# A change to a kernel

A Trainium2 kernel in Tile. Each change is traced through the code before it is run; then its result is given, and at the end why.

## The inputs

From the reference program:

~~~python
kernel_name = 'mk_adaln_ffn_d1_seqx_r2_f89b1b'
~~~

The reference program's inputs, by name, type and shape:

~~~text
x: float32 [8, 1024, 512]
cond_512: float32 [8, 256]
L0_cond_weight: float32 [512, 512]
L0_cond_bias: float32 [512]
L0_cond_affine_w: float32 [512, 256]
L0_cond_affine_b: float32 [512]
L0_ffn_router_w: float32 [64, 512]
L0_ffn_e_bias: float32 [64]
L0_ffn_gate_w: float32 [64, 512, 256]
L0_ffn_up_w: float32 [64, 512, 256]
L0_ffn_down_w: float32 [64, 256, 512]
L0_ffn_sh_gate_w: float32 [512, 1024]
L0_ffn_sh_up_w: float32 [512, 1024]
L0_ffn_sh_down_w: float32 [1024, 512]
~~~

## The kernel

This version passes the check below. Parts that the changes do not touch are left out, as marked.

~~~python
from contextlib import ExitStack
import numpy as np
import concourse.bacc as bacc
import concourse.bass as bass
import concourse.tile as tile
from concourse import mybir
from concourse._compat import with_exitstack
from concourse.bass_utils import run_bass_kernel_spmd
F32 = mybir.dt.float32
F32R = mybir.dt.float32r
I32 = mybir.dt.int32
AF = mybir.ActivationFunctionType
ALU = mybir.AluOpType
AX = mybir.AxisListType
ET = mybir.EngineType
PSUM = bass.MemoryType.PSUM
IOA = bass.IndirectOffsetOnAxis
P = 128
B, L, C = 8, 1024, 512
N = B * L
WD = 256
E, K, H, HS = 64, 8, 256, 1024
G, EPG, TG = 8, 8, 4
TT = 512
NT = N // TT
# ... lines 26 to 51 stand in the diff
    nc = tc.nc
    V, S, PE, GP, SP = nc.vector, nc.scalar, nc.tensor, nc.gpsimd, nc.sync
    def sub(o, a, b):
        V.tensor_tensor(o, a, b, ALU.subtract)
    def split(hi, lo, src):
        S.copy(hi, src)
        sub(lo, src, hi.bitcast(F32))
    y_d = nc.dram_tensor("y_d", [N + NTRASH, C], F32).ap()
    yT_d = nc.dram_tensor("yT_d", [NT, P, KC * TT], F32).ap()
    tab_d = nc.dram_tensor("tab_d", [P * NSB, 2], I32).ap()
    pp = ctx.enter_context(tc.tile_pool(name="pp", bufs=1, reuse_waits="tile"))
    cs = pp.tile([P, C_END], F32, name="cs")
    ident = cs[:, C_ID:C_ID + P]
    ones = cs[:, C_ONE:C_ONE + P]
    idr = pp.tile([P, P], F32R, name="idr")
    tokw = pp.tile([P, NSB, 2], I32, name="tokw")
    iexp = pp.tile([1, NE], I32, name="iexp")
# ... lines 69 to 75 stand in the diff
    hp = dctx.enter_context(tc.tile_pool(name="hp", bufs=2, reuse_waits="tile"))
    psg = dctx.enter_context(tc.tile_pool(name="psg", bufs=3, space=PSUM, reuse_waits="tile"))
    score = rp.tile([P, NB, E], F32, name="score")
    mask = rp.tile([P, E, NB], F32, name="mask")
    ebb = rp.tile([P, E], F32, name="ebb")
    guh, gul = {}, {}
    ys = {}
    hb = {}
    def gate_up(j, c):
        yh, yl = ys[j]
        pr = []
        for q in range(2):
            p_ = psg.tile([P, TT], F32, name="gu")
            n = 0
            for k in range(KC):
                for w_, y_ in ((guh[c], yh), (guh[c], yl), (gul[c], yh)):
                    PE.matmul(p_, lhsT=w_[:, q * KC + k], rhs=y_[k], start=n == 0, stop=n == 3 * KC - 1)
                    n += 1
            pr.append(p_)
        hb[j, c] = pr
    def hidden(j, c):
        pr = hb[j, c]
        h = hp.tile([P, TT], F32, name="h", bufs=1)
        hh = hp.tile([P, TT], F32R, name="hh")
        hl = hp.tile([P, TT], F32R, name="hl")
        S.activation(h, pr[0], AF.Silu)
        V.tensor_tensor(h, h, pr[1], ALU.mult)
        split(hh, hl, h)
        hb[j, c] = (hh, hl)
    gur = {}
    def fetch_gu(hc, stage, bufs):
        gur[hc] = stage.tile([P, 2 * KC, P], F32, name="gur", bufs=bufs)
        SP.dma_start(gur[hc], shgu[hc])
    def load_gu(hc):
        raw = gur.pop(hc)
        guh[hc] = sw_of(hc).tile([P, 2 * KC, P], F32R, name=f"guh{hc}")
        gul[hc] = sw_of(hc).tile([P, 2 * KC, P], F32R, name=f"gul{hc}")
        split(guh[hc], gul[hc], raw)
# ... lines 114 to 118 left out
    rank0 = rp.tile([P, NBC, G, G], F32, name="rank0")
    V.memset(rank0, 0.0)
    def route_mask(c):
        bs = slice(c * NBC, (c + 1) * NBC)
        sb = rp.tile([P, NBC, E], F32, name="sb")
        e1 = rp.tile([P, NBC, E], F32, name="e1")
        V.tensor_tensor(sb, score[:, bs], ebb.unsqueeze(1).to_broadcast([P, NBC, E]), ALU.add)
# ... lines 126 to 128 left out
        m1 = rp.tile([P, NG], F32, name="m1")
        m2 = rp.tile([P, NG], F32, name="m2")
        cn = rp.tile([P, NG], F32, name="cn")
        V.tensor_reduce(m1, s4, axis=AX.X, op=ALU.max)
        yield 1.3
        V.tensor_tensor(e4, s4, m1.unsqueeze(2).to_broadcast([P, NG, EPG]), ALU.is_equal)
        V.tensor_reduce(cn, e4, axis=AX.X, op=ALU.add)
        yield 1.3
        V.scalar_tensor_tensor(e4, e4, -BIG, s4, ALU.mult, ALU.add)
        V.tensor_reduce(m2, e4, axis=AX.X, op=ALU.max)
        yield 1.3
        V.tensor_scalar(cn, cn, 1.5, -BIG, ALU.is_lt, ALU.mult)
        V.tensor_tensor(cn, cn, m1, ALU.add)
        V.tensor_tensor(m2, m2, cn, ALU.max)
        V.tensor_tensor(m1, m1, m2, ALU.add)
        gs = m1.rearrange("p (b g) -> p b g", g=G)
        for g in range(G):
            if g:
                V.tensor_tensor(rank0[:, :, g, :g], gs[:, :, :g], gs[:, :, g:g + 1].to_broadcast([P, NBC, g]), ALU.is_ge)
            if g < G - 1:
                V.tensor_tensor(rank0[:, :, g, g + 1:], gs[:, :, g + 1:], gs[:, :, g:g + 1].to_broadcast([P, NBC, G - 1 - g]), ALU.is_gt)
            if g == 3:
                yield 0.8
        yield 0.8
        V.tensor_reduce(cn, rank0.rearrange("p b g j -> p (b g) j"), axis=AX.X, op=ALU.add)
        V.tensor_scalar(cn, cn, TG - 0.5, -BIG, ALU.is_gt, ALU.mult)
        yield 1
        V.tensor_tensor(s4, s4, cn.unsqueeze(2).to_broadcast([P, NG, EPG]), ALU.add)
        yield 0.7
        v8 = rp.tile([P, NBC, 8], F32, name="v8")
        for b in range(NBC):
            V.max(v8[:, b], sb[:, b])
            V.match_replace(e1[:, b], v8[:, b], sb[:, b], -2.0 * BIG)
            if b == NBC // 2:
                yield 1.2
        yield 1.2
        V.tensor_scalar(mask[:, :, bs].rearrange("p e b -> p b e"), e1, -1.5 * BIG, None, ALU.is_lt)
        yield 0.7
    with ExitStack() as actx:
        wa = actx.enter_context(tc.tile_pool(name="wa", bufs=1, reuse_waits="tile"))
        xa = actx.enter_context(tc.tile_pool(name="xa", bufs=2, reuse_waits="tile"))
        psa = actx.enter_context(tc.tile_pool(name="psa", bufs=1, space=PSUM, reuse_waits="tile"))
        xs, xhl, st = {}, {}, {}
        af = xa.tile([P, 2, C], F32, name="af", tag="yf")
        SP.dma_start(af, affT.rearrange("(k p) o -> p k o", p=P))
        cd = wa.tile([P, 2, B], F32, name="cd")
        S.dma_start(cd, condT.rearrange("(k p) b -> p k b", p=P))
        vc = wa.tile([P, 2, KC], F32, name="vc")
        S.dma_start(vc, vecs)
        wr = xa.tile([P, KC, C], F32, name="wr", tag="yf")
        wv = wT.rearrange("(k p) o -> k p o", p=P)
        def load_x(j):
            xs[j] = [xa.tile([P, TT], F32, name="xr", bufs=6) for _ in range(KC)]
            for k in range(KC):
                SP.dma_start(xs[j][k], xT[j, :, k * TT:(k + 1) * TT])
        xs[0] = [xa.tile([P, TT], F32, name="xr", bufs=6) for _ in range(KC)]
        for k in range(KC):
            SP.dma_start(wr[:, k], wv[k])
            S.dma_start(xs[0][k], xT[0, :, k * TT:(k + 1) * TT])
# ... lines 188 to 199 left out
        def styles():
            ps0 = []
            for m in range(KC):
                tag = "py" if m < KC - 1 else "psm"
                ps0.append(psa.tile([P, B], F32, name="ps0", tag=tag, bufs=3 if m < KC - 1 else 1))
# ... lines 205 to 220 left out
        def demodulation():
# ... lines 222 to 231 left out
            V.tensor_scalar(t0, t0, -0.5, 1.5, ALU.mult, ALU.add)
            V.tensor_tensor(dc, dc, t0, ALU.mult)
        z = xa.tile([P, C], F32, name="z", tag="yt")
        V.memset(z, 0.0)
        for r in range(NTRASH // P):
            SP.dma_start(y_d[N + r * P:N + (r + 1) * P], z)
            SP.dma_start(out[N + r * P:N + (r + 1) * P], z)
        def split_x(j, k):
# ... lines 240 to 242 left out
            h = xa.tile([P, TT], F32R, name="xh", bufs=6)
            l = xa.tile([P, TT], F32R, name="xl", bufs=6)
            S.activation(h, xs[j][k], AF.Copy, scale=sty[:, k, b:b + 1])
            V.scalar_tensor_tensor(l, xs[j][k], sty[:, k, b:b + 1], h.bitcast(F32), ALU.mult, ALU.subtract)
            xhl[j][0].append(h)
            xhl[j][1].append(l)
        pys = {}
        def cond(j, m, each=lambda k: None):
# ... lines 251 to 254 left out
            yh.append(yp.tile([P, TT], F32R, name="yh"))
            yl.append(yp.tile([P, TT], F32R, name="yl"))
            py = psa.tile([P, TT], F32, name="py", bufs=3)
            n = 0
            for k in range(KC):
                for w_, x_ in ((wh, hs), (wh, ls), (wl, hs)):
                    PE.matmul(py, lhsT=w_[:, k, m * P:(m + 1) * P], rhs=x_[k], start=n == 0, stop=n == 3 * KC - 1)
# ... lines 262 to 264 left out
        def cond_out(j, m):
            b = j * TT // L
            yf, yh, yl = st[j]
            py = pys.pop((j, m))
            S.activation(yf[:, m], py, AF.Identity, bias=vc[:, 0, m:m + 1], scale=dc[:, m, b:b + 1])
            V.tensor_scalar(yf[:, m], yf[:, m], 256.0, -256.0, ALU.min, ALU.max)
            S.copy(yh[m], yf[:, m])
        def cond_lo(j, m):
            yf, yh, yl = st[j]
            sub(yl[m], yf[:, m], yh[m].bitcast(F32))
            rows(j, m)
            if j < NT - 1:
                SP.dma_start(yT_d[j, :, m * TT:(m + 1) * TT], yf[:, m])
        lts = {}
        def logits(j):
# ... lines 280 to 282 left out
            for k in range(KC):
                for y_ in (yh, yl):
                    PE.matmul(plt, lhsT=rhl[:, k].rearrange("p a e -> p (a e)"), rhs=y_[k], start=n == 0, stop=n == 2 * KC - 1)
                    n += 1
            lts[j] = xa.tile([P, TT], F32, name="lt")
            S.copy(lts[j], plt)
        yts = {}
        def rows(j, m):
# ... lines 291 to 294 left out
            if m == KC - 1:
                for q in range(4):
                    SP.dma_start(
                        y_d[j * TT:(j + 1) * TT, q * P:(q + 1) * P].rearrange("(t a) c -> a t c", a=32),
                        yt[32 * q:32 * q + 32].rearrange("p t m b -> p t (m b)"),
                    )
        def scores(j):
            plg = psa.tile([P, 4, 2, E], F32, name="psm")
            for s in range(4):
                PE.transpose(plg[:, s].rearrange("p a e -> p (a e)"), lts[j][:, s * P:(s + 1) * P], ident)
            lg = xa.tile([P, 4, E], F32, name="lg")
            S.copy(lg, plg[:, :, 0])
            V.tensor_tensor(lg, lg, plg[:, :, 1], ALU.add)
            S.activation(score[:, 4 * j:4 * j + 4], lg, AF.Sigmoid)
            del st[j]
            del lts[j]
        with tc.manual_schedule(engines={ET.PE, ET.Activation, ET.DVE}):
            styles()
            for j in range(NT):
# ... lines 314 to 318 left out
                for m in range(KC):
                    if j == 0 and m == 0:
                        cond(0, 0, demod_sum)
                        cond(0, 1)
                        demodulation()
                    elif j or m > 1:
                        cond(j, m)
# ... lines 326 to 334 left out
                if j == 0:
                    V.tensor_copy(idr, ident)
                    split(rhl[:, :, 0], rhl[:, :, 1], rr)
                if j in GUA:
                    load_gu(GUA.index(j))
            cond_lo(NT - 1, KC - 1)
            ys[NT - 1] = st[NT - 1][1:]
            gate_up(NT - 1, 0)
            scores(NT - 2)
# ... lines 344 to 497 stand in the diff
        psb = bctx.enter_context(tc.tile_pool(name="psb", bufs=1, space=PSUM, reuse_waits="tile"))
        sbt = rctx.enter_context(tc.tile_pool(name="sbt", bufs=1, side="right", reuse_waits="tile"))
        psr = rctx.enter_context(tc.tile_pool(name="psr", bufs=1, space=PSUM, side="right", reuse_waits="tile"))
        dnh, dnl = {}, {}
        def fetch_dn(hc):
            gur["d", hc] = xb.tile([P, C], F32, name="dnr", tag="gur")
            SP.dma_start(gur["d", hc], shdn[hc * P:(hc + 1) * P])
        def load_dn(hc):
            raw = gur.pop(("d", hc))
            dnh[hc] = pools["swb"].tile([P, C], F32R, name=f"dnh{hc}")
            dnl[hc] = pools["swb"].tile([P, C], F32R, name=f"dnl{hc}")
            split(dnh[hc], dnl[hc], raw)
        def route_slots():
            for c in range(NB // NBC):
                for cost in route_mask(c):
                    yield cost
            rt = sbt.tile([P, E], F32, name="rt")
            for a in range(0, E, 16):
# ... lines 516 to 595 stand in the diff
            for i, a in enumerate(range(0, E, 8)):
                sc = rp.tile([P, 8, NB], F32, name="sc", tag="sb")
                scf = sc.rearrange("p e b -> p (e b)")
                mk = mask[:, a:a + 8]
                V.tensor_tensor_scan(scf, ones[:, 0:1].to_broadcast([P, 8 * NB]), mk.rearrange("p e b -> p (e b)"), last, ALU.mult, ALU.add)
                V.tensor_copy(car[:, i:i + 1], scf[:, 8 * NB - 1:])
                last = car[:, i:i + 1]
# ... lines 603 to 613 stand in the diff
                bl = slice(c * 8, (c + 1) * 8)
                mv = mask[:, :, bl].rearrange("p e b -> p b e")
                p8 = sbt.tile([P, 8, 8], F32, name="p8")
                for b in range(8):
                    V.max(p8[:, b], mv[:, b])
                yield 1.1
                w8 = sbt.tile([P, 8, 8], F32, name="w8")
                for k in range(K):
                    q = rp.tile([P, 8, E], F32, name="q", tag="e1")
                    V.tensor_tensor(q, mv, p8[:, :, k:k + 1].to_broadcast([P, 8, E]), ALU.is_equal)
                    V.tensor_tensor(q, q, score[:, bl], ALU.mult)
                    V.tensor_reduce(w8[:, :, k:k + 1], q, axis=AX.X, op=ALU.add)
                    yield 1.9
                ws = sbt.tile([P, 8], F32, name="ws")
                V.tensor_reduce(ws, w8, axis=AX.X, op=ALU.add)
                V.tensor_scalar(ws, ws, 1.0e-20, None, ALU.add)
                V.reciprocal(ws, ws)
                tw = twa[:, c]
                V.tensor_tensor(tw[:, :, :, 1].bitcast(F32), w8, ws.unsqueeze(2).to_broadcast([P, 8, 8]), ALU.mult)
                GP.iota(tw[:, :, :, 0], pattern=[[P, 8], [0, 8]], base=c * 8 * P, channel_multiplier=1)
                V.tensor_scalar(p8, p8, -1.0, None, ALU.add)
                si = sbt.tile([P, 8, 8], I32, name="si")
                lo = sbt.tile([P, 8, 8], I32, name="lo")
                yield 1.7
                rr_ = sbt.tile([P, 8, 8], F32, name="rr_")
                r1 = sbt.tile([P, 8, 8], F32, name="r1")
                r2 = sbt.tile([P, 8, 8], F32, name="r2")
# ... lines 641 to 647 stand in the diff
                    V.tensor_scalar(o_, rr_, gp[:, b:b + 1], gs[:, b:b + 1], ALU.is_ge, ALU.mult)
                    if b < TBITS - 1:
                        V.tensor_tensor(r1, r1, r2, ALU.max)
                V.tensor_scalar(si, si, 7, None, ALU.logical_shift_right)
                V.tensor_tensor(si, si, r1, ALU.add)
                V.scalar_tensor_tensor(ad, lo, float(NSB), si, ALU.mult, ALU.add)
                yield 1.8
                for b in range(8):
                    for k in range(K):
                        i_ = GP.indirect_dma_start(tab_d, IOA(ad[:, b, k:k + 1], 0), tw[:, b, k], None)
                        i_ = getattr(i_, "ins", i_)
                        if c or b or k:
                            tc.declare_no_dep(i_, group="slots", reason="each slot is written once")
                        tc.add_to_no_dep_group("slots", i_)
                    yield 0
# ... lines 663 to 669 stand in the diff
        def fetch_y(j, k):
            gur["y", j, k] = xb.tile([P, TT], F32, name="yr", tag="gur")
            SP.dma_start(gur["y", j, k], yT_d[j, :, k * TT:(k + 1) * TT])
        def load_y(j, k):
            yh, yl = ys.setdefault(j, ([], []))
            yh.append(yp.tile([P, TT], F32R, name="yh"))
            yl.append(yp.tile([P, TT], F32R, name="yl"))
            split(yh[k], yl[k], gur.pop(("y", j, k)))
        acc = {}
        def down(j, c):
            hh, hl = hb.pop((j, c))
            if c == 0:
                acc[j] = [psb.tile([P, C], F32, name=f"po{s}") for s in range(4)]
            for s in range(4):
                ts = slice(s * P, (s + 1) * P)
                for n, (h_, w_) in enumerate(((hh, dnh), (hh, dnl), (hl, dnh))):
                    PE.matmul(acc[j][s], lhsT=h_[:, ts], rhs=w_[c], start=c == 0 and n == 0, stop=c == HC - 1 and n == 2)
        xn = {}
        def fetch_res(j):
            for s in range(4):
                r = j * TT + s * P
                xn[s] = xb.tile([P, C], F32, name="xn", bufs=4)
                SP.dma_start(xn[s], x[r:r + P])
        def finish(j):
            for s in range(4):
                r = j * TT + s * P
# ... lines 696 to 702 stand in the diff
            def fetch(f, g, *a):
                f(*a)
                todo.append((g, a))
            fetch(fetch_dn, load_dn, 0)
            for i, (j, c) in enumerate(steps):
                nxt = steps[i + HC][0] if i + HC < len(steps) else None
                if i:
                    gate_up(j, c)
                now, todo[:] = todo[:], []
                if c == HC - 1:
                    for g, a in now:
# ... lines 714 to 716 left out
                if c < HC - 1:
                    for g, a in now:
                        g(*a)
                if i == len(steps) - 3:
                    assert next(rgen, None) is None
                    rctx.close()
                    c0 = cctx.enter_context(tc.tile_pool(name="c0", bufs=1, side="right", reuse_waits="tile"))
                    psc0 = cctx.enter_context(tc.tile_pool(name="psc0", bufs=1, space=PSUM, side="right", reuse_waits="tile"))
                    allot(c0, kinds, FIRST)
                    allot(psc0, pkinds, dict(pt=1))
# ... lines 727 to 735 stand in the diff
                        finish(steps[i - 1][0])
                if i + 1 < HC:
                    fetch(fetch_dn, load_dn, i + 1)
                if i + len(GUA) < HC:
                    fetch(lambda hc: fetch_gu(hc, xb, 2), load_gu, i + len(GUA))
                if nxt is not None and c >= 4:
                    for k in ((0,), (1,), (2, 3), ())[c - 4]:
                        fetch(fetch_y, load_y, nxt, k)
# ... lines 744 to 752 stand in the diff
    dctx.close()
# ... lines 754 to 772 stand in the diff
)
def _layout(i):
    f = {k: np.asarray(v) for k, v in i.items()}
    a = {}
    x2 = f["x"].reshape(N, C)
    a["x"] = x2
    a["xT"] = x2.reshape(NT, TT, KC, P).transpose(0, 3, 2, 1).reshape(NT, P, KC * TT)
    a["condT"] = f["cond_512"].T
    a["wT"] = f["L0_cond_weight"].T
    a["vecs"] = np.stack([f["L0_cond_bias"].reshape(KC, P).T, f["L0_cond_affine_b"].reshape(KC, P).T], 1)
# ... lines 783 to 785 left out
    gu_ = lambda w: w.reshape(E, KC, 4, 32, H).transpose(0, 1, 3, 2, 4).reshape(E, P, KC * H)
    dn_ = f["L0_ffn_down_w"].reshape(E, 2, P, C).transpose(0, 2, 1, 3).reshape(E, P, 2 * C)
    a["wexp"] = np.concatenate([gu_(f["L0_ffn_gate_w"]), gu_(f["L0_ffn_up_w"]), dn_], 2)
    gu = np.stack([f["L0_ffn_sh_gate_w"], f["L0_ffn_sh_up_w"]], 0)
# ... lines 790 to 792 left out
    return {k: np.ascontiguousarray(v) for k, v in a.items()}
def kernel(**inputs):
# ... lines 795 to 797 left out
    for name, shape in _SHAPES.items():
        assert arrays[name].shape == shape, (name, arrays[name].shape)
        args.append(nc.dram_tensor(f"in_{name}", shape, F32, kind="ExternalInput").ap())
    out = nc.dram_tensor("out_0", (N + NTRASH, C), F32, kind="ExternalOutput").ap()
# ... lines 802 to 804 left out
    return r.results[0]["out_0"][:N].reshape(B, L, C)
~~~

## The check

Each version is built for the chip and then run in the instruction-level simulator with its race detector on. The run must end, and the outputs must be finite and agree with the reference within bounds. A version can fail by a data race, a semaphore race, a deadlock, NaN or inf, wrong values, a read of memory that it has not written, or a refusal by the build. The simulator fills memory that was never written with NaN and refuses most reads of bytes that still belong to an earlier tile. Tile gives a tile its slot at its first write; tiles of one tag take their slots in the order in which the code first writes them, while other ready work may be reordered; a deadlock over slots is found when the kernel is built.

## Change 1, to the kernel above

~~~diff
--- before.py
+++ after.py
@@ -26,26 +26,28 @@
 NB = N // P
 KC = C // P
 HC = HS // P
-IT = 256
-NU = N * K // IT
-NX = E // 2
-NSB = (NU + NX) * 2
+QT = 512
+NU = N * K // QT
+NX = E // 4
+NSB = (NU + NX) * 4
 NH = E
-NF = NU - NH // 2
-NE = NH + NF + NX
-NTRASH = 2 * P
-TBITS = 5
+NP = E
+NF = NU - NH // 4 - NP // 2
+NE = NH + NP + NF + NX
+NTRASH = 4 * P
+TBITS = 4
 GROUPS = [(b, 1 << b) for b in range(TBITS - 1, -1, -1)] + [(TBITS, 1)]
 BIG = 1.0e30
 C_ID, C_TRI, C_CUM, C_ONE, C_IOTA = 0, 128, 256, 320, 448
-C_END = C_IOTA + NH + NF + 16
+C_GRP = C_IOTA + NH + NP + NF
+C_END = C_GRP + 8
 def _consts():
     c = np.zeros((P, C_END), np.float32)
     c[:, C_ID:C_ID + P] = np.eye(P)
     c[:, C_TRI:C_TRI + P] = np.triu(np.ones((P, P)), 1)
     c[:E, C_CUM:C_CUM + E] = np.triu(np.ones((E, E)))
     c[:, C_ONE:C_ONE + P] = 1.0
-    c[:, C_IOTA:C_END] = np.concatenate([np.arange(NH), NH + 2 * np.arange(NF), 2 * np.arange(16)])[None, :]
+    c[:, C_IOTA:C_END] = np.concatenate([np.arange(NH), NH + 2 * np.arange(NP), NH + 2 * NP + 4 * np.arange(NF), 4 * np.arange(8)])[None, :]
     return c
 @with_exitstack
 def body(ctx, tc, xT, x, condT, wT, vecs, affT, rwT, ebias, wexp, shgu, shdn, cst, out):
@@ -69,7 +71,7 @@
     tbit = pp.tile([P, 8], I32, name="tbit")
     dctx = ExitStack()
     rctx, cctx = ExitStack(), ExitStack()
-    FIRST = dict(xgm=6, wgm=2, wdm=3, dh=1, dl=1, gh=1, gl=1, xh=1, xl=1)
+    FIRST = dict(xg=2, wg=2, wd=2, gh=1, gl=1, xh=1, xl=1)
     sw = rctx.enter_context(tc.tile_pool(name="sw", bufs=1, side="right", reuse_waits="tile"))
     rp = rctx.enter_context(tc.tile_pool(name="rp", bufs=1, side="right", reuse_waits="tile"))
     yp = dctx.enter_context(tc.tile_pool(name="yp", bufs=6, reuse_waits="tile"))
@@ -344,154 +346,192 @@
             hidden(NT - 1, 0)
             logits(NT - 1)
             scores(NT - 1)
-    wg = {"main": [None] * 2, "tail": [None] * 2}
-    wd = {"main": [None] * 3, "tail": [None] * 3}
-    xg = {"main": [None] * 6, "tail": [None] * 4}
-    gh, gl, xh, xl, dh, dl, hh, hl = ([None] * 3 for _ in range(8))
-    pt, pg, pu, po, hf = ([None] * 2 for _ in range(5))
-    oc = [None] * 4
+    wg, wd, xg, gh, gl, xh, xl, dh, dl, hh, hl, hf, oc, pt, po = ([None] * 2 for _ in range(15))
+    pg = [None] * 4
     kinds = [
-        (wg["main"], [P, 2048], F32, "wgm"), (wd["main"], [P, 1024], F32, "wdm"), (xg["main"], [P, C], F32R, "xgm"),
-        (gh, [P, 2048], F32R, "gh"), (gl, [P, 2048], F32R, "gl"), (xh, [P, KC, IT], F32R, "xh"), (xl, [P, KC, IT], F32R, "xl"),
-        (dh, [P, 1024], F32R, "dh"), (dl, [P, 1024], F32R, "dl"), (hh, [P, 2, IT], F32R, "hh"), (hl, [P, 2, IT], F32R, "hl"),
-        (hf, [P, 2, IT], F32, "hf"), (oc, [P, C], F32, "oc"),
-        (wg["tail"], [P, 2048], F32, "wgt"), (wd["tail"], [P, 1024], F32, "wdt"), (xg["tail"], [P, C], F32R, "xgt"),
+        (wg, [P, 2048], F32, "wg"), (wd, [P, 1024], F32, "wd"), (xg, [P, 4, C], F32R, "xg"),
+        (gh, [P, 2048], F32R, "gh"), (gl, [P, 2048], F32R, "gl"), (xh, [P, KC, QT], F32R, "xh"), (xl, [P, KC, QT], F32R, "xl"),
+        (dh, [P, 1024], F32R, "dh"), (dl, [P, 1024], F32R, "dl"), (hh, [P, 2, QT], F32R, "hh"), (hl, [P, 2, QT], F32R, "hl"),
+        (hf, [P, QT], F32, "hf"), (oc, [P, 4, C], F32, "oc"),
     ]
-    pkinds = [
-        (pt, [P, KC, P], F32R, "pt"), (pg, [P, 2, IT], F32, "pg"), (pu, [P, 2, IT], F32, "pu"), (po, [P, C], F32, "po"),
-    ]
+    pkinds = [(pt, [P, KC, P], F32R, "pt"), (pg, [P, QT], F32, "pg"), (po, [P, C], F32, "po")]
     def allot(pool, kinds, most):
         for lst, shape, dt, name in kinds:
             for q in range(min(len(lst), most.get(name, len(lst)) if most else len(lst))):
                 if lst[q] is None and (not most or name in most):
                     lst[q] = pool.tile(shape, dt, name=f"{name}{q}")
     held = {}
+    bank = [0]
+    def next_pg():
+        bank[0] += 1
+        return pg[bank[0] % 4]
     class Unit:
-        def __init__(self, unit, block, nb, rings, seq, turn, a, b):
-            self.unit, self.block, self.nb, self.t = unit, block, nb, rings
-            self.seq, self.turn, self.a, self.b = seq, turn, a, b
-            self.q = seq % 2
-            self.loaded, self.ready = "", False
-        def x(self, s):
-            r = xg[self.t]
-            return r[(2 * self.turn + s) % len(r)]
-    def load(u, when=None, parts="gdx"):
-        u.loaded += parts
+        def __init__(self, unit, block, nb, q):
+            self.unit, self.block, self.nb, self.q = unit, block, nb, q % 2
+            self.loaded, self.ready = False, False
+    def load(u, when=None):
+        u.loaded = True
         e = SP.value_load(iexp[0:1, u.unit:u.unit + 1], min_val=0, max_val=E - 1)
-        for a, ws in enumerate((wg[u.t], wd[u.t])):
-            if "gd"[a] not in parts:
-                continue
-            q = u.turn % len(ws)
-            src = wexp[bass.ds(e, 1), :, 2048 * a:2048 + 1024 * a].rearrange("a p f -> p (a f)")
-            c, had = when, held.pop((u.t, a, q), None)
-            if when is None:
-                c = None if had is None else e != had
-                held[u.t, a, q] = e
+        had = held.pop(u.q, None)
+        c = when
+        if when is None:
+            c = None if had is None else e != had
+            held[u.q] = e
+        for dst, lo, n in ((wg[u.q], 0, 2048), (wd[u.q], 2048, 1024)):
+            src = wexp[bass.ds(e, 1), :, lo:lo + n].rearrange("a p f -> p (a f)")
             if c is None:
-                SP.dma_start(ws[q], src)
+                SP.dma_start(dst, src)
             else:
-                SP.dma_start(ws[q], src, cond=c)
-        for s in range(u.nb if "x" in parts else 0):
-            GP.indirect_dma_start(u.x(s).bitcast(F32), None, y_d, IOA(tokw[:, u.block + s, 0:1], 0))
-    def prep_x(u, s, p_):
+                SP.dma_start(dst, src, cond=c)
+        for s in range(u.nb):
+            GP.indirect_dma_start(xg[u.q][:, s].bitcast(F32), None, y_d, IOA(tokw[:, u.block + s, 0:1], 0))
+    def turn_x(u, s):
         for k in range(KC):
-            PE.transpose(p_[:, k], u.x(s)[:, k * P:(k + 1) * P], idr)
+            PE.transpose(pt[s % 2][:, k], xg[u.q][:, s, k * P:(k + 1) * P], idr)
+    def prep_x(u, s):
+        p_ = pt[s % 2]
         sl = slice(s * P, (s + 1) * P)
-        S.copy(xh[u.a][:, :, sl], p_.bitcast(F32))
-        sub(xl[u.a][:, :, sl], p_.bitcast(F32), xh[u.a][:, :, sl].bitcast(F32))
-    def prep_w(u):
-        w_, h_, l_ = wg[u.t][u.turn % 2], gh[u.a], gl[u.a]
-        for c in range(0, 2048, 1024):
-            split(h_[:, c:c + 1024], l_[:, c:c + 1024], w_[:, c:c + 1024])
-    def gate_up_c(u, between):
-        h, g_, u_ = hf[u.q], pg[u.q], pu[u.q]
-        if u.nb == 1:
-            n = 0
-            for k in range(KC):
-                for x_, w_ in ((xh, gh), (xl, gh), (xh, gl)):
-                    wv = w_[u.a].rearrange("p (o k h) -> p k o h", o=2, k=KC)
-                    PE.matmul(g_, lhsT=x_[u.a][:, k, :P], rhs=wv[:, k], start=n == 0, stop=n == 3 * KC - 1)
-                    n += 1
-                if k == 1:
-                    between()
-            split(dh[u.b], dl[u.b], wd[u.t][u.turn % 3])
-            S.activation(h[:, 0], g_[:, 0], AF.Silu)
-            V.tensor_tensor(h[:, 0], h[:, 0], g_[:, 1], ALU.mult)
-            return
-        for o, p_ in ((0, g_), (1024, u_)):
+        S.copy(xh[u.q][:, :, sl], p_.bitcast(F32))
+        sub(xl[u.q][:, :, sl], p_.bitcast(F32), xh[u.q][:, :, sl].bitcast(F32))
+    def prep_w(u, c):
+        sl = slice(c * 1024, (c + 1) * 1024)
+        split(gh[u.q][:, sl], gl[u.q][:, sl], wg[u.q][:, sl])
+    def prep_d(u):
+        split(dh[u.q], dl[u.q], wd[u.q])
+    def part(u, o, m, out):
+        n, w = 0, u.nb * P
+        for k in range(KC):
+            c = 1024 * o + k * H + m * P
+            for w_, x_ in ((gh, xh), (gh, xl), (gl, xh)):
+                PE.matmul(out, lhsT=w_[u.q][:, c:c + P], rhs=x_[u.q][:, k, :w], start=n == 0, stop=n == 3 * KC - 1)
+                n += 1
+    def half(u, i, out):
+        n = 0
+        for k in (0, 1) if i == 0 else (2, 3):
+            for x_, w_ in ((xh, gh), (xl, gh), (xh, gl)):
+                wv = w_[u.q].rearrange("p (o k h) -> p k o h", o=2, k=KC)
+                PE.matmul(out.rearrange("p (o h) -> p o h", o=2), lhsT=x_[u.q][:, k, :P], rhs=wv[:, k], start=n == 0 and i == 0, stop=n == 5 and i == 1)
+                n += 1
+    def gate_up_c(u):
+        if u.nb == 4:
             for m in range(2):
-                n = 0
-                for k in range(KC):
-                    c = o + k * H + m * P
-                    for w_, x_ in ((gh, xh), (gh, xl), (gl, xh)):
-                        PE.matmul(p_[:, m], lhsT=w_[u.a][:, c:c + P], rhs=x_[u.a][:, k], start=n == 0, stop=n == 3 * KC - 1)
-                        n += 1
-            if o == 0:
-                between()
-        split(dh[u.b], dl[u.b], wd[u.t][u.turn % 3])
-        S.activation(h, g_, AF.Silu)
-        V.tensor_tensor(h, h, u_, ALU.mult)
-        split(hh[u.b], hl[u.b], h)
+                g_, u_ = next_pg(), next_pg()
+                h = hf[m]
+                part(u, 0, m, g_)
+                yield None
+                part(u, 1, m, u_)
+                def first(g_=g_, u_=u_, h=h):
+                    S.activation(h, g_, AF.Silu)
+                    V.tensor_tensor(h, h, u_, ALU.mult)
+                def second(h=h, m=m):
+                    split(hh[u.q][:, m], hl[u.q][:, m], h)
+                yield first, second
+        elif u.nb == 2:
+            g_, u_ = next_pg(), next_pg()
+            h = hf[u.q]
+            for o, p_ in ((0, g_), (1, u_)):
+                for m in range(2):
+                    part(u, o, m, p_[:, m * 256:(m + 1) * 256])
+                    if o == 0 and m == 1:
+                        yield lambda: S.activation(h, g_, AF.Silu), lambda: None
+                    elif m == 0:
+                        yield None
+            def second():
+                o_ = [a[u.q][:, :, :256] for a in (hh, hl)]
+                split(*o_, h.rearrange("p (m s) -> p m s", m=2))
+            yield lambda: V.tensor_tensor(h, h, u_, ALU.mult), second
+        else:
+            p_ = next_pg()
+            h = hf[u.q]
+            half(u, 0, p_)
+            yield None
+            half(u, 1, p_)
+            def first():
+                S.activation(h[:, :256], p_[:, :256], AF.Silu)
+                V.tensor_tensor(h[:, :256], h[:, :256], p_[:, 256:], ALU.mult)
+            yield first, lambda: None
     def turn_h(u):
-        h, p_ = hf[u.q], pu[u.q]
+        p_ = next_pg()
         for m in range(2):
-            PE.transpose(p_[:, m, :P], h[:, 0, m * P:(m + 1) * P], ident)
-        split(hh[u.b][:, :, :P], hl[u.b][:, :, :P], p_[:, :, :P])
+            PE.transpose(p_[:, m * P:(m + 1) * P], hf[u.q][:, m * P:(m + 1) * P], ident)
+        split(hh[u.q][:, :, :P], hl[u.q][:, :, :P], p_[:, :2 * P].rearrange("p (m s) -> p m s", m=2))
     def down_c(u):
-        prev = None
+        prev = []
         for s in range(u.nb):
-            p_ = po[(u.seq + s) % 2]
+            p_ = po[s % 2]
             n = 0
             for k in range(2):
                 for h_, w_ in ((hh, dh), (hh, dl), (hl, dh)):
-                    PE.matmul(p_, lhsT=h_[u.b][:, k, s * P:(s + 1) * P], rhs=w_[u.b][:, k * C:(k + 1) * C], start=n == 0, stop=n == 5)
+                    PE.matmul(p_, lhsT=h_[u.q][:, k, s * P:(s + 1) * P], rhs=w_[u.q][:, k * C:(k + 1) * C], start=n == 0, stop=n == 5)
                     n += 1
-            ob = oc[(2 * u.seq + s) % 4]
-            wgt = tokw[:, u.block + s, 1:2].bitcast(F32)
-            S.mul(ob, p_, wgt)
-            i_ = GP.indirect_dma_start(out, IOA(tokw[:, u.block + s, 0:1], 0), ob, None, compute_op=ALU.add)
+            S.mul(oc[u.q][:, s], p_, tokw[:, u.block + s, 1:2].bitcast(F32))
+            i_ = GP.indirect_dma_start(out, IOA(tokw[:, u.block + s, 0:1], 0), oc[u.q][:, s], None, compute_op=ALU.add)
             i_ = getattr(i_, "ins", i_)
-            if s:
-                tc.declare_no_dep(i_, prev, reason="an item's rows differ")
-            prev = i_
+            for p in prev:
+                tc.declare_no_dep(i_, p, reason="a unit's rows differ")
+            prev.append(i_)
     def step(j, units):
         last = units[j - 1] if j >= 1 else None
-        def between():
-            if last is not None and last.nb == 1:
+        cur = units[j] if 0 <= j < len(units) else None
+        nxt = units[j + 1] if 0 <= j + 1 < len(units) else None
+        for u in units[max(j + 1, 0):j + 3]:
+            if not u.loaded:
+                load(u)
+        todo = []
+        if nxt is not None and not nxt.ready:
+            todo = list(range(nxt.nb))
+        turned = last is None or last.nb > 1
+        turns, w = len(todo), 0
+        def turn_more(n):
+            got = [todo.pop(0) for _ in range(min(n, len(todo)))]
+            for s in got:
+                turn_x(nxt, s)
+            return got
+        ask = 1 if cur is None or cur.nb > 1 else 2
+        for i, after in enumerate(gate_up_c(cur) if cur is not None else ()):
+            got = turn_more(ask)
+            if not turned:
                 turn_h(last)
-        for u in units[max(j + 1, 0):j + 3]:
-            rest = "".join(q for q in "gdx" if q not in u.loaded)
-            if rest:
-                load(u, None, rest)
-        if 0 <= j + 1 < len(units) and not units[j + 1].ready:
-            for s in range(units[j + 1].nb):
-                prep_x(units[j + 1], s, pt[(units[j + 1].seq + s) % 2])
-            prep_w(units[j + 1])
-        if 0 <= j < len(units):
-            gate_up_c(units[j], between)
-        else:
-            between()
+                turned = True
+            if after is None:
+                for s in got:
+                    prep_x(nxt, s)
+                if i == 2:
+                    prep_d(cur)
+                continue
+            after[0]()
+            for s in got:
+                prep_x(nxt, s)
+            after[1]()
+            if cur.nb == 1:
+                prep_d(cur)
+            if nxt is not None and not nxt.ready:
+                for c in range(w, w + 1 if cur.nb > 1 else 2):
+                    prep_w(nxt, c)
+                w += 1
+        while todo:
+            for s in turn_more(2):
+                prep_x(nxt, s)
+        if cur is None and nxt is not None and not nxt.ready:
+            for c in range(2):
+                prep_w(nxt, c)
+        if not turned:
+            turn_h(last)
         if last is not None:
             down_c(last)
-    units, nh, nf = [], 0, 0
-    for i in range(NH + NF):
-        if i % 9 in (6, 8):
-            units.append(Unit(nh, nh, 1, "tail", i, nh, i % 3, i % 3))
-            nh += 1
-        else:
-            units.append(Unit(NH + nf, NH + 2 * nf, 2, "main", i, nf, i % 3, i % 3))
-            nf += 1
-    groups, r, turn = {}, 0, 0
-    for n, (b, size) in enumerate(GROUPS):
-        j = 9 * (9 + 4 * n) + 2
-        fa = [q for q in range(3) if q != (j + 1) % 3]
-        fb = [q for q in range(3) if q != j % 3]
-        groups[j] = (b, [
-            Unit(NH + NF + r + q, 2 * (NU + r + q), 2, "tail", j + 1 + q, turn + q, fa[q % 2], fb[q % 2])
-            for q in range(size)
-        ])
+    units, count = [], [0, 0, 0]
+    for i in range(NH + NP + NF):
+        kind = (2, 0, 1, 2, 0, 1, 2, 0, 1, 2, 0, 1, 2)[i % 13]
+        n = count[kind]
+        count[kind] += 1
+        units.append((
+            lambda: Unit(n, n, 1, i), lambda: Unit(NH + n, NH + 2 * n, 2, i), lambda: Unit(NH + NP + n, NH + 2 * NP + 4 * n, 4, i),
+        )[kind]())
+    assert count == [NH, NP, NF]
+    groups, r = [], 0
+    for b, size in GROUPS:
+        groups.append((b, [Unit(NH + NP + NF + r + q, 4 * (NU + r + q), 4, q) for q in range(size)]))
         r += size
-        turn += size
     with ExitStack() as bctx:
         pools["swb"] = bctx.enter_context(tc.tile_pool(name="swb", bufs=1, reuse_waits="tile"))
         xb = bctx.enter_context(tc.tile_pool(name="xb", bufs=2, reuse_waits="tile"))
@@ -516,80 +556,92 @@
                 V.tensor_reduce(rt[:, a:a + 16], mask[:, a:a + 16], axis=AX.X, op=ALU.add)
                 yield 1.1
             ps = psr.tile([P, 512], F32, name="ps")
-            ecnt = sbt.tile([E, 8], F32, name="ecnt")
+            ecnt = sbt.tile([E, 12], F32, name="ecnt")
             eci = sbt.tile([E, 4], I32, name="eci")
             PE.matmul(ps[:E, 0:1], lhsT=rt, rhs=ones[:, 0:1], start=True, stop=True)
             V.tensor_scalar(ecnt[:, 0:1], ps[:E, 0:1], float(P - 1), None, ALU.add)
             V.tensor_copy(eci[:, 0:1], ecnt[:, 0:1])
             V.tensor_scalar(eci[:, 0:1], eci[:, 0:1], 7, None, ALU.logical_shift_right)
-            V.tensor_scalar(eci[:, 1:2], eci[:, 0:1], 1, None, ALU.logical_shift_right)
-            V.tensor_scalar(eci[:, 2:3], eci[:, 0:1], 1, None, ALU.bitwise_and)
-            V.tensor_copy(ecnt[:, 1:3], eci[:, 1:3])
-            yield 1.5
-            PE.matmul(ps[:E, 1:3], lhsT=cs[:E, C_CUM:C_CUM + E], rhs=ecnt[:, 1:3], start=True, stop=True)
-            PE.matmul(ps[:, 3:5], lhsT=ones[:E], rhs=ecnt[:, 1:3], start=True, stop=True)
-            V.tensor_copy(ecnt[:, 3:5], ps[:E, 1:3])
-            ti = sbt.tile([P, 4], I32, name="ti")
+            V.tensor_scalar(eci[:, 1:2], eci[:, 0:1], 2, None, ALU.logical_shift_right)
+            V.tensor_scalar(eci[:, 2:3], eci[:, 0:1], 1, 1, ALU.logical_shift_right, ALU.bitwise_and)
+            V.tensor_scalar(eci[:, 3:4], eci[:, 0:1], 1, None, ALU.bitwise_and)
+            V.tensor_copy(ecnt[:, 1:4], eci[:, 1:4])
+            yield 1.7
+            PE.matmul(ps[:E, 1:4], lhsT=cs[:E, C_CUM:C_CUM + E], rhs=ecnt[:, 1:4], start=True, stop=True)
+            PE.matmul(ps[:, 4:7], lhsT=ones[:E], rhs=ecnt[:, 1:4], start=True, stop=True)
+            ti = sbt.tile([P, 8], I32, name="ti")
             tf = sbt.tile([P, 4], F32, name="tf")
             tb = sbt.tile([P, 2, 8], I32, name="tb")
             gp = sbt.tile([P, 8], F32, name="gp")
             gs = sbt.tile([P, 8], F32, name="gs")
-            V.tensor_scalar(ti[:, 0:1], ps[:, 4:5], 1.0, None, ALU.add)
+            V.tensor_scalar(ti[:, 0:1], ps[:, 6:7], 1.0, None, ALU.add)
             V.tensor_scalar(ti[:, 1:2], ti[:, 0:1], 1, None, ALU.logical_shift_right)
             V.tensor_copy(tf[:, 0:1], ti[:, 1:2])
-            V.tensor_scalar(ti[:, 2:3], ps[:, 3:4], tf[:, 0:1], float(-NU), ALU.add, ALU.add)
-            V.tensor_scalar(tbit[:, TBITS:TBITS + 1], ti[:, 2:3], TBITS, None, ALU.logical_shift_right)
-            V.tensor_tensor(ti[:, 3:4], ti[:, 2:3], tbit[:, TBITS:TBITS + 1], ALU.subtract)
-            yield 1.2
+            V.tensor_scalar(ti[:, 2:3], ps[:, 5:6], tf[:, 0:1], 1.0, ALU.add, ALU.add)
+            V.tensor_scalar(ti[:, 3:4], ti[:, 2:3], 1, None, ALU.logical_shift_right)
+            V.tensor_copy(tf[:, 1:2], ti[:, 3:4])
+            V.tensor_scalar(ti[:, 4:5], ps[:, 4:5], tf[:, 1:2], float(-NU), ALU.add, ALU.add)
+            V.tensor_scalar(tbit[:, TBITS:TBITS + 1], ti[:, 4:5], TBITS, None, ALU.logical_shift_right)
+            V.tensor_tensor(ti[:, 5:6], ti[:, 4:5], tbit[:, TBITS:TBITS + 1], ALU.subtract)
+            yield 1.8
             off = 0
             for b in range(TBITS - 1, -1, -1):
-                V.tensor_scalar(tbit[:, b:b + 1], ti[:, 3:4], b, 1, ALU.logical_shift_right, ALU.bitwise_and)
-                V.tensor_scalar(tb[:, 0, b:b + 1], ti[:, 3:4], b + 1, b + 1, ALU.logical_shift_right, ALU.logical_shift_left)
-                V.tensor_scalar(tb[:, 1, b:b + 1], tb[:, 0, b:b + 1], -2.0, 2.0 * off, ALU.mult, ALU.add)
+                V.tensor_scalar(tbit[:, b:b + 1], ti[:, 5:6], b, 1, ALU.logical_shift_right, ALU.bitwise_and)
+                V.tensor_scalar(tb[:, 0, b:b + 1], ti[:, 5:6], b + 1, b + 1, ALU.logical_shift_right, ALU.logical_shift_left)
+                V.tensor_scalar(tb[:, 1, b:b + 1], tb[:, 0, b:b + 1], -4.0, 4.0 * off, ALU.mult, ALU.add)
                 off += 1 << b
             yield 1.5
             V.tensor_copy(gp[:, :TBITS], tb[:, 0, :TBITS])
             V.memset(gp[:, TBITS:TBITS + 1], float(off))
             V.tensor_tensor(gs[:, :TBITS], tb[:, 1, :TBITS], tbit[:, :TBITS], ALU.mult)
-            V.tensor_scalar(ecnt[:, 5:6], ecnt[:, 3:4], tf[:E, 0:1], 2.0, ALU.add, ALU.mult)
+            V.tensor_scalar(ecnt[:, 4:5], ps[:E, 1:2], tf[:E, 1:2], 4.0, ALU.add, ALU.mult)
+            V.tensor_scalar(ecnt[:, 5:6], ps[:E, 2:3], tf[:E, 0:1], 2.0, ALU.add, ALU.mult)
+            V.tensor_copy(ecnt[:, 6:7], ps[:E, 3:4])
             g2 = sbt.tile([E, 8], F32, name="g2")
             ex = sbt.tile([E, NX], F32, name="ex")
-            V.tensor_scalar(g2[:, :TBITS + 1], gp[:E, :TBITS + 1], 2.0, 2.0 * NU, ALU.mult, ALU.add)
+            V.tensor_scalar(g2[:, :TBITS + 1], gp[:E, :TBITS + 1], 4.0, 4.0 * NU, ALU.mult, ALU.add)
             off = 0
             for b, n in GROUPS:
-                V.tensor_scalar(ex[:, off:off + n], cs[:E, C_END - 16:C_END - 16 + n], g2[:, b:b + 1], None, ALU.add)
+                V.tensor_scalar(ex[:, off:off + n], cs[:E, C_GRP:C_GRP + n], g2[:, b:b + 1], None, ALU.add)
                 off += n
-            yield 1.5
+            yield 1.8
             ic = sbt.tile([E, NE], F32, name="ic")
-            for o, blk in ((0, cs[:E, C_IOTA:C_END - 16]), (NH + NF, ex)):
+            for o, blk in ((0, cs[:E, C_IOTA:C_GRP]), (NE - NX, ex)):
                 q = ic[:, o:o + blk.shape[-1]]
                 V.tensor_scalar(q, blk, ecnt[:, 4:5], None, ALU.is_ge)
                 V.scalar_tensor_tensor(q, blk, ecnt[:, 5:6], q, ALU.is_ge, ALU.add)
+                V.scalar_tensor_tensor(q, blk, ecnt[:, 6:7], q, ALU.is_ge, ALU.add)
             PE.matmul(ps[:1, 192:192 + NE], lhsT=ones[:E, 0:1], rhs=ic, start=True, stop=True)
-            dg = sbt.tile([E, 3, E], F32, name="dg")
-            e6 = sbt.tile([E, 4], F32, name="e6")
-            V.tensor_scalar(e6[:, 1:2], ecnt[:, 5:6], float(P), None, ALU.mult)
-            V.scalar_tensor_tensor(e6[:, 0:1], ecnt[:, 1:2], -float(IT), e6[:, 1:2], ALU.mult, ALU.add)
-            V.tensor_tensor(e6[:, 2:3], ecnt[:, 4:5], ecnt[:, 2:3], ALU.subtract)
+            dg = sbt.tile([E, 5, E], F32, name="dg")
+            e6 = sbt.tile([E, 8], F32, name="e6")
+            V.tensor_scalar(e6[:, 1:2], ecnt[:, 4:5], float(P), None, ALU.mult)
+            V.scalar_tensor_tensor(e6[:, 0:1], ecnt[:, 1:2], -float(QT), e6[:, 1:2], ALU.mult, ALU.add)
+            V.scalar_tensor_tensor(e6[:, 2:3], ecnt[:, 2:3], -2.0, ecnt[:, 5:6], ALU.mult, ALU.add)
             V.scalar_tensor_tensor(e6[:, 2:3], e6[:, 2:3], float(P), e6[:, 1:2], ALU.mult, ALU.subtract)
-            yield 1.8
-            for q in range(3):
+            V.scalar_tensor_tensor(e6[:, 3:4], ecnt[:, 2:3], 2.0 * P, e6[:, 1:2], ALU.mult, ALU.add)
+            V.tensor_tensor(e6[:, 4:5], ecnt[:, 6:7], ecnt[:, 3:4], ALU.subtract)
+            V.tensor_tensor(e6[:, 4:5], e6[:, 4:5], ecnt[:, 5:6], ALU.subtract)
+            V.tensor_scalar(e6[:, 4:5], e6[:, 4:5], float(P), None, ALU.mult)
+            yield 2.0
+            for q in range(5):
                 V.tensor_scalar(dg[:, q], ident[:E, :E], e6[:, q:q + 1], None, ALU.mult)
             ie = sbt.tile([1, 2, NE], F32, name="ie")
             V.tensor_scalar(ie[:, 0], ps[:1, 192:192 + NE], E - 0.5, -float(E), ALU.is_gt, ALU.mult)
             V.tensor_tensor(ie[:, 1], ie[:, 0], ps[:1, 192:192 + NE], ALU.add)
+            V.tensor_scalar(ie[:, 0], ie[:, 1], E - 0.5, -float(E), ALU.is_gt, ALU.mult)
+            V.tensor_tensor(ie[:, 1], ie[:, 0], ie[:, 1], ALU.add)
             V.tensor_scalar(iexp, ie[:, 1], float(E - 1), None, ALU.min)
             PE.matmul(ps[:, 64:128], lhsT=cs[:, C_TRI:C_TRI + P], rhs=rt, start=True, stop=True)
-            PE.matmul(ps[:, 192:192 + 3 * E], lhsT=ones[:E], rhs=dg.rearrange("p a e -> p (a e)"), start=True, stop=True)
-            yield 2.0
+            PE.matmul(ps[:, 192:192 + 5 * E], lhsT=ones[:E], rhs=dg.rearrange("p a e -> p (a e)"), start=True, stop=True)
+            yield 2.5
             bs = sbt.tile([P, E], F32, name="bs")
             ec = sbt.tile([P, E], F32, name="ec")
-            odd = sbt.tile([P, 2, E], F32, name="odd")
+            odd = sbt.tile([P, 4, E], F32, name="odd")
             V.tensor_tensor_scan(ec, ones[:, 0:1].to_broadcast([P, E]), rt, 0.0, ALU.mult, ALU.add)
             V.tensor_tensor(bs, rt, ec, ALU.subtract)
             V.tensor_tensor(bs, bs, ps[:, 64:128], ALU.add)
             V.tensor_tensor(bs, bs, ps[:, 192:192 + E], ALU.add)
-            V.tensor_copy(odd, ps[:, 192 + E:192 + 3 * E].rearrange("p (a e) -> p a e", e=E))
+            V.tensor_copy(odd, ps[:, 192 + E:192 + 5 * E].rearrange("p (a e) -> p a e", e=E))
             yield 1.3
             last = 0.0
             car = sbt.tile([P, 8], F32, name="car")
@@ -603,11 +655,15 @@
                 V.tensor_tensor(sc, sc, bs[:, a:a + 8].unsqueeze(2).to_broadcast([P, 8, NB]), ALU.add)
                 yield 1.9
                 dd = rp.tile([P, 8, NB], F32, name="dd", tag="e1")
-                V.tensor_tensor(dd, sc, odd[:, 0, a:a + 8].unsqueeze(2).to_broadcast([P, 8, NB]), ALU.is_gt)
-                V.tensor_tensor(dd, dd, odd[:, 1, a:a + 8].unsqueeze(2).to_broadcast([P, 8, NB]), ALU.mult)
+                d2 = rp.tile([P, 8, NB], F32, name="d2")
+                for d_, o_ in ((dd, 0), (d2, 2)):
+                    V.tensor_tensor(d_, sc, odd[:, o_, a:a + 8].unsqueeze(2).to_broadcast([P, 8, NB]), ALU.is_gt)
+                    V.tensor_tensor(d_, d_, odd[:, o_ + 1, a:a + 8].unsqueeze(2).to_broadcast([P, 8, NB]), ALU.mult)
+                    yield 1.4
+                V.tensor_tensor(dd, dd, d2, ALU.add)
                 V.tensor_tensor(sc, sc, dd, ALU.add)
                 V.tensor_tensor(mk, mk, sc, ALU.mult)
-                yield 1.9
+                yield 2.1
             twa = tokw[:, :N * K // P].rearrange("p (c b k) w -> p c b k w", b=8, k=K)
             ada = sbt.tile([P, NB // 8, 8, K], I32, name="ada")
             for c in range(NB // 8):
@@ -641,7 +697,7 @@
                 ad = ada[:, c]
                 V.tensor_copy(si, p8)
                 V.tensor_scalar(lo, si, P - 1, None, ALU.bitwise_and)
-                V.tensor_scalar(ad, si, 8, None, ALU.logical_shift_right)
+                V.tensor_scalar(ad, si, 9, None, ALU.logical_shift_right)
                 V.tensor_scalar(rr_, ad, float(-NU), None, ALU.add)
                 for b in range(TBITS - 1, -1, -1):
                     o_ = r1 if b == TBITS - 1 else r2
@@ -663,7 +719,7 @@
             GP.dma_start(tokw, tab_d.rearrange("(p s) w -> p s w", p=P))
             yield 0
         tini = tokw
-        GP.iota(tini[:, :, 0].rearrange("p (s two) -> p s two", two=2), pattern=[[0, NSB // 2], [P, 2]], base=N, channel_multiplier=1)
+        GP.iota(tini[:, :, 0].rearrange("p (s four) -> p s four", four=4), pattern=[[0, NSB // 4], [P, 4]], base=N, channel_multiplier=1)
         GP.memset(tini[:, :, 1], 0)
         SP.dma_start(tab_d.rearrange("(p s) w -> p s w", p=P), tini)
         rgen = route_slots()
@@ -696,7 +752,7 @@
                 V.tensor_tensor(xn[s], xn[s], acc[j][s], ALU.add)
                 SP.dma_start(out[r:r + P], xn[s])
             del acc[j]
-        with tc.manual_schedule(engines={ET.PE, ET.SP, ET.Activation, ET.DVE}):
+        with tc.manual_schedule(engines={ET.PE, ET.SP, ET.Activation, ET.DVE, ET.Pool}):
             order = [NT - 1] + list(range(NT - 1))
             steps = [(j, c) for j in order for c in range(HC)]
             todo = []
@@ -727,9 +783,11 @@
                     load(units[0])
                     load(units[1])
                 if i == len(steps) - 2:
-                    prep_w(units[0])
+                    prep_w(units[0], 0)
+                    prep_w(units[0], 1)
                 if i == len(steps) - 1:
-                    prep_x(units[0], 0, pt[0])
+                    turn_x(units[0], 0)
+                    prep_x(units[0], 0)
                 if i:
                     down(*steps[i - 1])
                     if c == 0:
@@ -744,9 +802,8 @@
                 if c == HC - 1:
                     fetch_res(j)
                 spent = 0.0
-                while i and spent < 2.0:
+                while i and spent < 3.6:
                     spent += next(rgen, 9.0)
-            prep_x(units[0], 1, pt[0])
             units[0].ready = True
             down(*steps[-1])
             finish(NT - 2)
@@ -754,19 +811,16 @@
     with cctx:
         allot(cctx.enter_context(tc.tile_pool(name="cp", bufs=1, reuse_waits="tile")), kinds, None)
         allot(cctx.enter_context(tc.tile_pool(name="psc", bufs=1, space=PSUM, reuse_waits="tile")), pkinds, None)
-        with tc.manual_schedule(engines={ET.PE, ET.SP, ET.Activation, ET.DVE}):
+        with tc.manual_schedule(engines={ET.PE, ET.SP, ET.Activation, ET.DVE, ET.Pool}):
             bits = [nc.values_load(tbit[0:1, b:b + 1], min_val=0, max_val=1) for b in range(TBITS + 1)]
             for j in range(-1, len(units) + 1):
-                for b, tail in [groups[j + 2]] if j + 2 in groups else []:
-                    for it in tail[:2]:
-                        load(it, bits[b] > 0)
                 step(j, units)
-                for b, tail in [groups[j]] if j in groups else []:
-                    with tc.If(bits[b] > 0):
-                        for q in range(-1, len(tail) + 1):
-                            step(q, tail)
-                    for q in [q for q in held if q[0] == "tail"]:
-                        del held[q]
+            for b, tail in groups:
+                held.clear()
+                load(tail[0], bits[b] > 0)
+                with tc.If(bits[b] > 0):
+                    for q in range(-1, len(tail) + 1):
+                        step(q, tail)
 _SHAPES = dict(
     xT=(NT, P, KC * TT), x=(N, C), condT=(WD, B), wT=(C, C), vecs=(P, 2, KC), affT=(WD, C), rwT=(C, E),
     ebias=(1, E), wexp=(E, P, 3072), shgu=(HC, P, 2 * KC * P), shdn=(HS, C), cst=(P, C_END),
~~~

### Trace

1. Hunks in order.
 - Constants: QT=512, NU=65536/512=128, NX=16, NSB=144*4=576, NH=NP=64, NF=128-16-32=80, NE=224, NTRASH=512, TBITS=4; the iota columns of `cs` change.
 - `FIRST`: counts of xg, wg, wd, gh, gl, xh, xl.
 - Unit code: `kinds`, `pkinds` (pt 2, pg 4, po 2 banks), `load`, `turn_x`/`prep_x`, `gate_up_c` as a generator, `down_c`, `step`, the unit list and the groups.
 - Routing: three block classes, `ps` columns, `ecnt`, `ti`, `e6`, `dg`, `odd`, new tag `d2`.
 - Addresses: shift by 9, table iota by fours.
 - Pool joins two of the manual schedules, those of the shared phase and of the last phase.
 - Prologue of `units[0]`: `prep_w` twice, `turn_x`/`prep_x` for block 0, the old block-1 call removed, budget 3.6.
 - Tail groups run after the main loop.

2. Constants. GROUPS sizes are 8+4+2+1+1=16=NX. The iota part has 64+64+80=208 columns plus 8, so C_GRP=656 and C_END=664. In `ic`, o=0 takes 208 columns and o=NE-NX=208 takes 16. They meet exactly.

3. Space. `FIRST` in KiB: xg 16, wg 16, wd 8, gh 8, gl 8, xh 8, xl 8 = 72. Before: 12+16+12+4+4+8+8+4+4 = 72. The c0 region keeps its size. The last phase holds 156 KiB of `kinds` plus about 9 KiB in `pp`, within about 208. PSUM there: 2+4+2 = 8 banks. The routing pools grow by 2048 bytes of `d2`, with about 1 KiB more for `dg` and `odd` and about as much less for `ic` and `ie`. The full total there needs left-out lines (NBC, `sw_of`), so it stays unformed.

4. Does the routing PSUM tile overrun its bank? `ps[:, 192:192 + 5 * E]` ends at 192+320=512, the last fp32 column of a bank. `ps[:1, 192:192 + NE]` ends at 416 and is read into `ie` and `iexp` in the code before the five-matrix matmul overwrites it. Columns 1:4 and 4:7 are disjoint, and each is a single start/stop matmul. Clearing bits elsewhere in the bank loses no open sum.

5. Is the three-class layout right? Singles begin at block 0, pairs at 2*ceil(T1/2), quads at 4*ceil((T2+tf0)/2). With T1, T2 ≤ 64, pairs end by block 192, where static quads start (64+2*64), and static pairs start at 64 ≥ T1. `ie` subtracts 64 twice, giving the expert in each class. Shifts: `e6[0]` is the quad start, `e6[1]` the quad end, `e6[2]` the jump to the pair start, `e6[3]` = `e6[1]`+256*pairs, `e6[4]` = 128*(single start - pair end in blocks). `odd` columns 0..3 are dg 1..4, and the loop uses (0,1) and (2,3). Both `dd` and `d2` are computed before `sc` changes. The positions agree.

6. Can the overflow count go negative or past the groups? Blocks are at least 65536/128=512, so units ≥128. At most 575 blocks plus 3 of rounding give 144 units, an overflow of ≤16: bit 4 set, remainder 15. That closes.

7. Trash rows. The iota gives N+p+128*f with f<4, below N+512. The `z` loop runs 4 times for `y_d` and `out`. The four scatters of one unit therefore name different trash rows, and one expert's tokens differ, which supports `declare_no_dep` inside a unit.

8. Does the route generator finish before the assert at step 61? The 1.9-cost items still go two per step. The scan part takes a few more steps, while the 1.3-cost items now go three per step. No failure follows from the printed lines.

9. Unit list. `kind` at i=0 is 2. The tuple's third lambda is `Unit(NH + NP + n, NH + 2 * NP + 4 * n, 4, i)`, called at once, so n=0 binds correctly: `units[0]` is unit 128, block 192, nb=4, q=0. Totals over 16 periods are 64, 64, 80, so the assert holds.

10. Who writes `xh[0]` for `units[0]`? In the last step of the shared phase: `turn_x(units[0], 0)` and `prep_x(units[0], 0)`. `prep_x` writes `sl = slice(0, 128)` of xh[0] and xl[0]. The old `prep_x(units[0], 1, pt[0])` is gone, and the next line is `units[0].ready = True`. Is the rest done in step(-1)? There cur=None and nxt=units[0], but `if nxt is not None and not nxt.ready` is false, so `todo` is []. `gate_up_c` is not run, and `while todo` does nothing. Only `load(units[1])` and the like could occur, and both are loaded already. So blocks 1, 2 and 3 get no `turn_x` or `prep_x`.

11. Step 0: cur=units[0], nb=4. The first generator turn runs `part(u, 0, 0, g_)` with `w = u.nb * P` = 512, giving `rhs=x_[u.q][:, k, :w]`, columns 0..511 of xh[0]. Before it `load(units[2])` writes only xg[0], wg[0] and wd[0]. `turn_more` comes after the matmuls of the first turn are traced and targets nxt=units[1], whose q is 1. Nothing has written columns 128..511 of xh[0] or xl[0].

12. What do those bytes hold? `xh` and `xl` count 1 each in `FIRST`, so they lie in c0 on the right side, where `sw`, `rp` and `sbt` were closed just before. They are unwritten bytes or bytes of closed tiles such as score or mask. The matmul reads 384 such columns per k on every schedule.

13. Remaining places. For later units, `todo = list(range(nxt.nb))`: a quad turns over 4 generator turns, or the `while todo` drain finishes it, and `pt[s % 2]` exists by then. `prep_w(nxt, c)` covers both halves: w=0 then w=1 for nb 4 and nb 2 (two non-None yields each), and both at once for nb=1. `prep_d(cur)` runs at i==2, or for nb=1 at its non-None turn, before `down_c`. In the tails `tail[0]` is not ready, so step(-1) turns all four blocks and prepares weights. Only the first unit is short.

14. Weighing. The read of xh[0][:, k, 128:512] is certain and comes with the first unit's first matmul. Space in the routing phase stays a small unknown. The forecast is a read of memory never written or still belonging to an earlier tile.

Verdict before the run: it reads memory that it has not written, or goes out of bounds (chance of passing: 4 in 100).

### Result

The version read memory that it had not written, or went out of bounds.

~~~text
RuntimeError: Attempt to read data for sbuf tensor xh0_11454 (id: 1308) accessed memory that's potentially conflicting with
  - guh1_580 (line 113, id: 116)
~~~

## Trying a fix

Steps 10 to 12 hold: `xh0` in the message is xh[0], whose columns 128..511 `gate_up_c(units[0])` reads unprepared, over bytes of the closed `guh1`. Blocks 1 to 3 need `turn_x` and `prep_x` after `pt[1]` exists. Step 13 missed `load(units[j + 2])` overwriting `wd[u.q]` before `prep_d(cur)`.

~~~diff
--- before.py
+++ after.py
@@ -475,7 +475,4 @@
         cur = units[j] if 0 <= j < len(units) else None
         nxt = units[j + 1] if 0 <= j + 1 < len(units) else None
-        for u in units[max(j + 1, 0):j + 3]:
-            if not u.loaded:
-                load(u)
         todo = []
         if nxt is not None and not nxt.ready:
@@ -510,4 +507,7 @@
                     prep_w(nxt, c)
                 w += 1
+        for u in units[max(j + 1, 0):j + 3]:
+            if not u.loaded:
+                load(u)
         while todo:
             for s in turn_more(2):
@@ -814,4 +814,7 @@
         with tc.manual_schedule(engines={ET.PE, ET.SP, ET.Activation, ET.DVE, ET.Pool}):
             bits = [nc.values_load(tbit[0:1, b:b + 1], min_val=0, max_val=1) for b in range(TBITS + 1)]
+            for s in range(1, units[0].nb):
+                turn_x(units[0], s)
+                prep_x(units[0], s)
             for j in range(-1, len(units) + 1):
                 step(j, units)
~~~

All 512 columns of xh[0] and xl[0] are now written before the first matmul, from `xg[0]` before `load(units[2])` reuses it, with both `pt` banks allotted. The moved loads come after `prep_d(cur)`, so dh and dl take the right expert, and each next unit is still loaded a step ahead. No tile is added. The remaining risk is a value or ordering fault in the routing or tails, which the stopped run may never have reached. Chance of passing: 80 in 100.

The patched version passed the check.

The run confirms that the patched version passes the check; it was not run on a chip. The patch cures both faults; the loads now follow the `gate_up_c` loop. "Blocks 1 to 3 need `turn_x` and `prep_x` after `pt[1]` exists" is too wide: block 2 uses `pt[0]`, so this holds for blocks 1 and 3. `prep_d(cur)` at the start of `step` was another place.

## Why change 1 failed

Two rules decide this, and both come from the code. First, whatever `ready` makes `step` skip must already be prepared, over the full width that the first consumer reads. Before the change, `units[0]` had two blocks, the prologue called `prep_x` for both, and `xh` was 256 columns wide. The change kept the flag for a unit of four blocks and prepared one.

Second, a tile that the kernel itself writes again, as `wd[u.q]` here, may be refilled only after the last read of what it holds has been traced. In the failing version `step(j)` loads `units[j + 2]` into `wd[u.q]`, and only later does `prep_d(cur)` read that slot, because `q % 2` is equal for both. Tile keeps that order, so a unit gets the down weights of the unit two later, unless the two share an expert. Before the change, three `wd` slots, picked by `u.turn % 3`, protected this read.

On a chip. Quads start at block 192 or earlier and end at block 512 or later, so blocks 193..195 hold real tokens. Their results would be computed from old bytes and added into `out`.

The trace in hindsight. Steps 10 and 11 decided the reported fault, and they hold.

Two steps are false. Step 8 says "the assert at step 61"; NT is 16 and HC is 8, so there are 128 steps and the assert stands at i = 125. Nothing later used the number. Step 13 says "Only the first unit is short" and accepts `prep_d(cur)` because it comes "before `down_c`"; it did not compare it with the load of `wd` in the same step. The failing run stopped at the first fault and does not show this one. The patched version mends both at once, so its pass does not show what the check would have said of the second alone.

The other printed counts recompute: 72 KiB for `FIRST`, 156 KiB of `kinds`, 8 PSUM banks, column 512, and 144 units.

Step 12 left the earlier owner open, with "score or mask" as examples; the message names `guh1`. The line of `sw_of` is left out, but `xh0` lies in a right-side pool and `swb` is still open on the other side, so `guh1` was a tile of `sw`. The space left open in step 3 is settled, since the failing version was built and reached the read, and the patched version adds no tile. The assert doubt of step 8 closes in the same way, since building passed it.

To carry over. When the unit order or unit size changes in a software pipeline, compare the block count of the first unit with what the hand-written code prepares before the first step that skips work on a ready flag, and with the width that the first consumer reads. When a ring of tiles that the kernel itself writes again gets shorter, check that each refill is traced after the last read of what the tile holds.
